# A change to a kernel

A Trainium2 kernel in raw Bass. Each change is traced through the code before it is run; then its result is given, and at the end why.

## The inputs

From the reference program:

~~~python
kernel_name = 'mk_audio_tower_d1_tok_audfeat256_r4_925321'
~~~

The reference program's inputs, by name, type and shape:

~~~text
x: float32 [128, 64, 750]
L0_tok_w: float32 [1, 64]
L0_tok_b: float32 [1]
L0_attn_w_qkv: float32 [192, 64]
L0_attn_b_qkv: float32 [192]
L0_attn_w_proj: float32 [64, 64]
L0_attn_b_proj: float32 [64]
L0_attn_scale: float32 []
L0_attn_riem_scale: float32 []
L0_attn_grassman_scale: float32 []
L0_attn_bn_gamma: float32 [24]
L0_attn_bn_beta: float32 [24]
L0_attn_bn_mean: float32 [24]
L0_attn_bn_var: float32 [24]
L0_attn_conv_w: float32 [8, 24]
L0_attn_conv_b: float32 [8]
L0_ffn_route_id: int32 [64]
L0_ffn_Wi: float32 [128, 64]
L0_ffn_bi: float32 [128]
L0_ffn_Wr: float32 [2, 16, 128, 128]
L0_ffn_br: float32 [2, 16, 128]
L0_ffn_Ws: float32 [2, 1, 128, 128]
L0_ffn_bs: float32 [2, 1, 128]
L0_ffn_Wo: float32 [64, 128]
L0_ffn_bo: float32 [64]
~~~

## The kernel

This version passes the check below. Parts that the changes do not touch are left out, as marked.

~~~python
from contextlib import ExitStack
import numpy as np
import concourse.bass as bass
import concourse.mybir as mybir
F32 = mybir.dt.float32
BF16 = mybir.dt.bfloat16
I32 = mybir.dt.int32
ALU = mybir.AluOpType
ACT = mybir.ActivationFunctionType
AX = mybir.AxisListType
B, C, T = 128, 64, 750
WIN = 8
N = (T + WIN - 1) // WIN
NP = 96
TP = N * WIN
H, D = 8, 8
PAIRS = B // 2
NT, NTAU = 6, 12
# ... lines 19 to 21 left out
CP = 4
NCH = PAIRS // CP
# ... lines 24 to 28 left out
def score_pair(pe, x_g, x_in, ps_score, k, a, n, turn):
    if n % 4 == 0:
        pe.wait_ge(x_in[a][n // 4], 16 * (turn + 1))
    for quarter in range(4):
        mm = pe.matmul(ps_score[32 * quarter:32 * quarter + 32, 0:TP // 4], k["score_w"][:, n, :],
                       x_g[:, a, n, quarter * (TP // 4):(quarter + 1) * (TP // 4)], start=(n == 0), stop=(n == GP - 1))
    return mm
def constants(nc, p, x_g, x_in, ps_score, k):
    sem = nc.semaphore
    with ExitStack() as ctx:
        param_in = ctx.enter_context(sem("param_in"))
        pool_step = ctx.enter_context(sem("pool_step"))
# ... lines 41 to 49 stand in the diff
        w_in = ctx.enter_context(nc.sbuf_tensor("w_in", [128, 4, 64], F32))
        wi_in = ctx.enter_context(nc.sbuf_tensor("wi_in", [128, 64], F32))
        wo_in = ctx.enter_context(nc.sbuf_tensor("wo_in", [64, 128], F32))
        bias_in = ctx.enter_context(nc.sbuf_tensor("bias_in", [35, 128], F32))
        cols = k["cols"]
        tokw, conv2, conv_rows = cols[:, 5:6], cols[:, 24:32], cols[:, 32:56]
        bn_col = cols[:, 8:12].rearrange("p (n v) -> p n v", n=2)
        route_f = ctx.enter_context(nc.sbuf_tensor("route_f", [1, 5, PAIRS], F32))
        ps_t = ctx.enter_context(nc.psum_tensor("ps_t", [128, 2, 512], F32))
        block = ctx.enter_context(nc.Block())
        LOADS = []
        marks = {}
        @block.sync
        def _(sp):
            def load(dst, src):
                sp.dma_start(dst, src).then_inc(param_in, 16)
                LOADS.append(1)
# ... lines 67 to 77 left out
        def _(pool):
            done = 0
            def step(ins):
                nonlocal done
                done += 1
                ins.then_inc(pool_step, 1)
                pool.wait_ge(pool_step, done)
# ... lines 85 to 94 left out
            for name in ("w_bd", "w_tok", "wi_bd", "delta_q", "mean_w"):
                step(pool.memset(k[name][:], 0.0))
                marks.setdefault("zeroed", done + 2)
            step(pool.memset(k["mask16"][:], 1.0))
# ... lines 99 to 106 stand in the diff
            m = k["mask16"][:]
            step(pool.affine_select(out=m, in_=m, compare_op=ALU.is_ge, fill=0.0, base=0,
                                    pattern=[[-8, 16]], channel_multiplier=1))
# ... lines 110 to 112 left out
            step(pool.affine_select(out=m, in_=m, compare_op=ALU.is_ge, fill=0.0, base=0,
                                    pattern=[[-2, PAIRS]], channel_multiplier=1))
            step(pool.affine_select(out=m, in_=m, compare_op=ALU.is_ge, fill=0.0, base=1,
                                    pattern=[[2, PAIRS]], channel_multiplier=-1))
            diagonal(k["delta_q"][:], 0, [[-8, 16], [-1, 8]], 1)
# ... lines 118 to 130 stand in the diff
            def step(ins):
                nonlocal done
                done += 1
                ins.then_inc(dve_step, 1)
                dve.wait_ge(dve_step, done)
            step(dve.memset(x_g[:, :, :, T:TP], 0.0))
            dve.wait_ge(param_in, 16 * n_loads)
            dve.wait_ge(pool_step, marks["score_w"])
# ... lines 139 to 152 left out
            step(dve.tensor_tensor(k["conv_const"], k["conv_const"], dot_sum[:], ALU.add))
            step(dve.tensor_scalar(k["conv1"], k["conv1"], bn_col[:, 0, 0:1], cols[:, 6:7], ALU.mult, ALU.mult))
# ... lines 155 to 178 left out
            step(dve.tensor_scalar(route_f[:, 3, :], route_f[:, 3, :], -float(EXP), None, ALU.add))
            step(dve.tensor_tensor(route_f[:, 3, :], route_f[:, 3, :], route_f[:, 1, :], ALU.mult))
            step(dve.tensor_scalar(k["route"][:, :], route_f[:, 3, :], float(EXP), None, ALU.add))
# ... lines 182 to 197 stand in the diff
            act.wait_ge(param_in, 16 * n_loads)
            for q in range(1, 2 * GROUP_LOADS):
                load_quarter(act, p["x"], x_g, x_in, q // GROUP_LOADS, q // GROUP_LOADS, q % GROUP_LOADS)
            act.wait_ge(dve_step, marks["bn"])
            act.activation(bn_rows[:, 3, :], bn_rows[:, 3, :], ACT.Sqrt).then_inc(act_step, 1)
            act.activation(bn_col[:, :, 1], bn_col[:, :, 1], ACT.Sqrt).then_inc(act_step, 1)
            act.wait_ge(pool_step, marks["pool"])
# ... lines 205 to 208 left out
        def _(pe):
            pe.wait_ge(param_in, 16 * n_loads)
            pe.wait_ge(pool_step, marks["score_w"])
            for s in range(4):
                mm = pe.transpose(ps_t[0:64, 0, s * 128:s * 128 + 128], w_in[:, s, :], k["ident"][:])
            mm = pe.transpose(ps_t[0:64, 1, 0:128], wi_in[:, :], k["ident"][:])
            for s in range(4):
                mm = pe.matmul(ps_t[64:128, 0, s * 128:s * 128 + 128], w_in[:, s, :], k["ident"][:], start=True, stop=True)
            mm.then_inc(pe_step, 1)
            pe.matmul(ps_t[64:128, 1, 0:128], wi_in[:, :], k["ident"][:], start=True, stop=True)
            pe.transpose(ps_t[:, 1, 128:192], wo_in[:, :], k["ident"][0:64, 0:64])
            pe.transpose(ps_t[:, 1, 192:227], bias_in[0:35, :], k["ident"][0:35, 0:35]).then_inc(pe_step, 1)
# ... lines 221 to 228 stand in the diff
    eng.dma_start(x_g[:, a, 4 * q:4 * q + 4, 0:T],
                  rows[:, slice(at, at + 4) if isinstance(g, int) else bass.ds(at, 4), :]).then_inc(x_in[a][q], 16)
def pool_windows(nc, x, x_g, x_in, ps_score, tokens, k):
    sem = nc.semaphore
    HP = GP // 2
    with ExitStack() as ctx:
        names = ("lo_zero scores_done scores_out maxima shifted exps sums_done inv_done weights_done hi_done rest_done "
                 "mid_done mid_moved lo_done spread_done even_done odd_out odd_done odd_pooled")
        s = {n: ctx.enter_context(sem("p_" + n)) for n in names.split()}
        soft = ctx.enter_context(nc.sbuf_tensor("soft", [64, N // 2, WIN], F32))
# ... lines 239 to 356 left out
                    dve.tensor_reduce(stat[:, 0, :], soft[:], AX.X, ALU.max).then_inc(s["maxima"], 1)
                    dve.wait_ge(s["maxima"], i + 1)
                    dve.tensor_tensor(soft[:], soft[:], over(stat[:, 0, :]), ALU.subtract).then_inc(s["shifted"], 1)
# ... lines 360 to 387 left out
def span(c, n):
    return slice(c * n, c * n + n) if isinstance(c, int) else bass.ds(c * n, n)
def staggered(eng, count, stages):
    last = max(lag for lag, _ in stages)
    def edge(c):
        for lag, part in stages:
# ... lines 394 to 404 left out
def later(c, behind):
    return not isinstance(c, int) or c >= behind
def centre(nc, x_cm, xc, rstd_t, width, k, o_cm=None):
    sem = nc.semaphore
# ... lines 409 to 412 left out
        sq = ctx.enter_context(nc.sbuf_tensor(tag + "sq", [128, 2, CP, width], F32))
# ... lines 414 to 482 left out
def project(nc, xc, rstd_t, gram, v_dram, top_dram, k):
    sem = nc.semaphore
    with ExitStack() as ctx:
# ... lines 486 to 491 left out
        gram_done = ctx.enter_context(sem("gram_done"))
        gram_out = ctx.enter_context(sem("gram_out"))
        stored = [ctx.enter_context(sem(f"stored{a}")) for a in range(2)]
# ... lines 495 to 497 left out
        tok = ctx.enter_context(nc.sbuf_tensor("tok", [96, 2, CP, 2, 192], F32))
        ps_rstd = ctx.enter_context(nc.psum_tensor("ps_rstd", [128, 512], F32))
        ps_tok = ctx.enter_context(nc.psum_tensor("ps_tok", [96, CP, 512], F32))
        ps_gram = ctx.enter_context(nc.psum_tensor("ps_gram", [128, 512], F32))
        block = ctx.enter_context(nc.Block())
        W = CP * NP
        def flat(view):
            return view.rearrange("p r m -> p (r m)")
        @block.sync
# ... lines 507 to 514 stand in the diff
                c = twice * 2
# ... lines 516 to 522 stand in the diff
                pe.wait_ge(masked, c + 1)
                pe.wait_ge(xn_done, c)
# ... lines 525 to 532 left out
            def grams(c, a):
                pe.wait_ge(gram_out, c)
                pe.wait_ge(tok_out, CP * (c + 1))
                for r in range(CP):
                    for b in range(2):
                        for j in range(4):
                            rows = tok[0:N, a, r, b, 32 * j:32 * j + 32]
                            mm = pe.matmul(ps_gram[32 * j:32 * j + 32, 64 * r + 32 * b:64 * r + 32 * b + 32], rows, rows,
# ... lines 541 to 547 left out
        def _(act):
            def keep(c, a):
                act.wait_ge(xn_done, c + 1)
                act.activation(xc[:, span(c, CP), :], xn[:, a], ACT.Copy).then_inc(xn_kept, 1)
            staggered(act, NCH, [(0, keep)])
        @block.vector
        def _(dve):
            def normed(c, a):
                dve.wait_ge(rstd_done, c + 1)
                if later(c, 2):
                    dve.wait_ge(tok_done, CP * (c - 1))
                    dve.wait_ge(xn_kept, c - 1)
                dve.tensor_tensor(xn[:, a], xc[:, span(c, CP), :], ps_rstd[:, 0:W].rearrange("p (r m) -> p r m", r=CP),
# ... lines 561 to 567 stand in the diff
                    dve.tensor_tensor(tok[:, a, r].rearrange("p b f -> p (b f)"), ps_tok[:, r, 0:384],
                                      k["bias_row"][:].rearrange("p b f -> p (b f)"), ALU.add).then_inc(tok_out, 1)
            def grams_out(c, a):
                dve.wait_ge(gram_done, c + 1)
                dve.tensor_tensor(own[:, a], ps_gram[:, 0:256].rearrange("p (b g e) -> p b e g", g=4, e=D),
                                  k["mask4"][:].unsqueeze(1).unsqueeze(1).broadcast_to([128, 2 * CP, D, 4]), ALU.mult).then_inc(gram_out, 1)
# ... lines 574 to 576 left out
def orthogonalise(nc, p, gram, m_t, top_dram, xn, q_cm, k_cm, k):
    sem = nc.semaphore
    KH = 2 * H
    with ExitStack() as ctx:
        top_in = ctx.enter_context(sem("top_in"))
        aug_zero = ctx.enter_context(sem("aug_zero"))
        turned = ctx.enter_context(sem("turned"))
        top_turned = ctx.enter_context(sem("top_turned"))
        dve_step = ctx.enter_context(sem("dve_step"))
# ... lines 586 to 594 left out
        top = ctx.enter_context(nc.sbuf_tensor("top", [128, D, KH, D], F32))
        rows = ctx.enter_context(nc.sbuf_tensor("head_rows", [128, KH, D, D], F32))
# ... lines 597 to 609 left out
        marks = {}
# ... lines 611 to 644 left out
            def step(ins):
                count(ins)
                dve.wait_ge(dve_step, done)
# ... lines 648 to 710 left out
        def _(pe):
# ... lines 712 to 722 left out
            for n, (l, lo, hi) in enumerate(EXPERT_BANKS):
# ... lines 724 to 729 left out
                if lo == EXP:
                    pe.matmul(bank, wr_in[:, l, EXP, :], k["ident"][:], start=True, stop=False)
                    mm = pe.matmul(bank, k["ident"][:], k["ident"][:], start=False, stop=True)
                else:
                    pe.matmul(bank, k["ident"][:], k["ffn_w"][:, EXP:EXP + 1, l, 0:HID].broadcast_to([128, hi - lo, HID]),
                              start=True, stop=False, skip_group_check=True)
                    for e in range(lo, hi):
                        mm = pe.matmul(bank[:, HID * (e - lo):HID * (e - lo) + HID], wr_in[:, l, e, :], k["ident"][:],
                                       start=False, stop=True, skip_group_check=True)
                mm.then_inc(experts_done, 1)
            pe.wait_ge(dve_step, marks["m"])
            for d in range(D):
                mm = pe.transpose(ps_turn[:, 2 + d // 4, 128 * (d % 4):128 * (d % 4) + 128],
                                  m_sum[:, d].rearrange("p b h e -> p (b h e)"), k["ident"][:])
                if d % 4 == 3:
                    mm.then_inc(m_turned, 1)
EXPERT_BANKS = [(l, EXP, EXP + 1) for l in range(LAYERS)] + [(l, e, e + 4) for l in range(LAYERS) for e in range(0, EXP, 4)]
DIAG_STEP = 2 + 6 * (D - 1) + 1
# ... lines 748 to 816 stand in the diff
                blocked(0, key).then_inc(s["keys_ready"], 1)
# ... lines 818 to 1005 stand in the diff
    sem = nc.semaphore
    with ExitStack() as ctx:
        names = ("masked rstd_done xn_done hid_done hid_out sel_done lay_done even_out odd_out "
                 "wo_done summed turned row_out")
        s = {n: ctx.enter_context(sem("f_" + n)) for n in names.split()}
        stored = [ctx.enter_context(sem(f"out_stored{a}")) for a in range(2)]
        def sb(name, shape):
            return ctx.enter_context(nc.sbuf_tensor(name, shape, F32))
# ... lines 1014 to 1018 left out
        rows = sb("rows", [N, 2, CP, 2 * C])
# ... lines 1020 to 1111 left out
        def _(dve):
# ... lines 1113 to 1127 left out
            def odd(c, a):
                for u in range(1, 2 * CP, 2):
# ... lines 1130 to 1133 left out
                    dve.tensor_scalar(hid[:, l + 1, :, r, :], ps[:, LAYER_BANKS[r], 0:2 * N].rearrange("p (b n) -> p b n", b=2),
                                      w_sel[:, a, r, l, HID:HID + 1], 0.0, ALU.add, ALU.max).then_inc(s["odd_out"], 1)
            staggered(dve, NCH, [(1, hidden_out), (2, residual), (0, normed), (1, odd)])
def audio_layer(nc, p, out, debug=None):
    with ExitStack() as ctx:
        def sb(name, shape, dt=F32):
            return ctx.enter_context(nc.sbuf_tensor(name, shape, dt))
        cols = sb("cols", [128, 56])
        k = {
            "ident": sb("ident", [128, 128]), "mask4": sb("mask4", [128, 4]),
                        "mean_w": sb("mean_w", [128, 128]), "w_bd": sb("w_bd", [128, 4, 128]), "w_tok": sb("w_tok", [128, 2, 192]),
            "pair_mask": sb("pair_mask", [128, PAIRS]), "batch_sel": sb("batch_sel", [128, 128]),
# ... lines 1146 to 1159 stand in the diff
            k["score_w"] = first.enter_context(nc.sbuf_tensor("score_w", [128, GP, 32], F32))
            k["pair_sel"] = first.enter_context(nc.sbuf_tensor("pair_sel", [128, 2, GP, 128], BF16))
            ps_score = first.enter_context(nc.psum_tensor("ps_score", [128, 512], F32))
            x_in = [[first.enter_context(nc.semaphore(f"x_in{a}{q}")) for q in range(GROUP_LOADS)] for a in range(2)]
            constants(nc, p, x_g, x_in, ps_score, k)
            pool_windows(nc, p["x"], x_g, x_in, ps_score, tokens, k)
        with nc.sbuf_tensor("q_cm", [128, PAIRS, NP], F32) as q_cm, nc.sbuf_tensor("k_cm", [128, PAIRS, NP], F32) as k_cm, \
                nc.sbuf_tensor("m_t", [128, PAIRS, D], F32) as m_t, nc.sbuf_tensor("rstd_t", [128, NP], F32) as rstd_t:
            with nc.sbuf_tensor("gram", [128, B, D], F32) as gram:
                with nc.sbuf_tensor("xc", [128, PAIRS, NP], F32) as xc:
# ... lines 1170 to 1175 left out
def laid_out(given):
    g = {name.replace("L0_", "").replace("attn_", "").replace("ffn_", ""): np.asarray(a) for name, a in given.items()}
    def col(a):
# ... lines 1179 to 1182 left out
    columns = [
        np.tile(g["b_qkv"].reshape(3, C).T, (2, 1)),
        np.tile(col(g["b_proj"]), (2, 1)),
        np.repeat(col(g["tok_b"]), 128, axis=0),
        np.tile(col(g["tok_w"]), (2, 1)),
        np.repeat(col(g["scale"]), 128, axis=0),
# ... lines 1189 to 1199 left out
    rows = [np.tile(g["b_qkv"], 2), g["bn_gamma"], g["bn_beta"], g["bn_mean"], g["bn_var"]]
# ... lines 1201 to 1221 left out
~~~

## The check

Each version is built for the chip and then run in the instruction-level simulator with its race detector on. The run must end, and the outputs must be finite and agree with the reference within bounds. A version can fail by a data race, a semaphore race, a deadlock, NaN or inf, wrong values, a read of memory that it has not written, or a refusal by the build. The simulator fills memory that was never written with NaN and refuses most reads of bytes that still belong to an earlier tile.

## Change 1, to the kernel above

~~~diff
--- before.py
+++ after.py
@@ -41,9 +41,9 @@
         dve_step = ctx.enter_context(sem("dve_step"))
         act_step = ctx.enter_context(sem("act_step"))
         pe_step = ctx.enter_context(sem("pe_step"))
-        upper_done = ctx.enter_context(sem("upper_done"))
+        heads_done = ctx.enter_context(sem("heads_done"))
         ones = ctx.enter_context(nc.sbuf_tensor("ones", [128, 1], F32))
-        upper = ctx.enter_context(nc.sbuf_tensor("upper", [128, 1], F32))
+        mix_rows = ctx.enter_context(nc.sbuf_tensor("mix_rows", [128, 64], F32))
         row_sel = ctx.enter_context(nc.sbuf_tensor("row_sel", [128, 2, 32], F32))
         bn_rows = ctx.enter_context(nc.sbuf_tensor("bn_rows", [128, 4, 24], F32))
         dot_sum = ctx.enter_context(nc.sbuf_tensor("dot_sum", [128, 1], F32))
@@ -99,8 +99,6 @@
             step(pool.memset(k["pair_mask"][:], 1.0))
             step(pool.memset(k["ln_eps"][:], LN_EPS))
             step(pool.memset(ones[:], 1.0))
-            step(pool.memset(upper[0:64, :], 0.0))
-            step(pool.memset(upper[64:128, :], 1.0))
             for b in range(2):
                 q = slice(64 * b, 64 * b + 64)
                 step(pool.memset(k["mean_w"][q, q], 1.0 / C))
@@ -118,13 +116,12 @@
             for quarter in range(4):
                 diagonal(row_sel[32 * quarter:32 * quarter + 32, quarter % 2, :], 0, [[-1, 32]], 1)
             marks["pool"] = done
-            pool.wait_ge(upper_done, 1)
+            pool.wait_ge(heads_done, 1)
             for t in range(NT):
-                step(pool.tensor_tensor(k["vmask"][:, t, :], k["hmask"][:], (ones if t < 4 else upper)[:, 0:1].broadcast_to([128, H]), ALU.mult))
-            for n, t in enumerate((0, 4)):
-                step(pool.tensor_tensor(k["den_w"][:, n, :].rearrange("p (o d) -> p o d", o=8),
-                                        k["vmask"][:, t, :].unsqueeze(2).broadcast_to([128, 8, 8]),
-                                        ones[:].unsqueeze(2).broadcast_to([128, 8, 8]), ALU.mult))
+                step(pool.tensor_copy(k["vmask"][:, t, :], k["hmask"][:]))
+            step(pool.tensor_tensor(k["den_w"][:].rearrange("p (o d) -> p o d", o=8),
+                                    k["hmask"][:].unsqueeze(2).broadcast_to([128, 8, 8]),
+                                    ones[:].unsqueeze(2).broadcast_to([128, 8, 8]), ALU.mult))
         @block.vector
         def _(dve):
             done = 0
@@ -182,16 +179,19 @@
             dve.wait_ge(pool_step, marks["pool"])
             step(dve.tensor_reduce(k["delta"][:], k["delta_q"][:].rearrange("p q m -> p m q"), AX.X, ALU.add))
             step(dve.tensor_tensor(k["hmask"][:], k["mask16"][:, 0:8], k["mask16"][:, 8:16], ALU.add))
-            step(dve.tensor_tensor(upper[:], upper[:], k["delta"][:, 7:8], ALU.mult))
-            step(dve.tensor_scalar(upper[:], upper[:], -1.0, 1.0, ALU.mult, ALU.add))
-            dve.sem_inc(upper_done, 1)
+            dve.sem_inc(heads_done, 1)
+            step(dve.tensor_tensor(k["hmask4"][:], k["hmask"][:, 0:4], k["hmask"][:, 4:8], ALU.add))
+            step(dve.tensor_scalar(k["pad_col"][:], k["delta"][:, 7:8], PAD_GAP, None, ALU.mult))
             for b in range(2):
                 step(dve.tensor_reduce(k["batch_sel"][:, 64 * b:64 * b + 1], k["ident"][:, b:128:2], AX.X, ALU.add))
                 step(dve.tensor_copy(k["batch_sel"][:, 64 * b + 1:64 * b + 64], k["batch_sel"][:, 64 * b:64 * b + 1].broadcast_to([128, 63])))
             step(dve.tensor_reduce(k["mask4"][:], k["mask16"][:].rearrange("p (j g) -> p g j", g=4), AX.X, ALU.add))
-            step(dve.tensor_tensor(k["mix_w"][:].rearrange("p (o m) -> p o m", o=8),
+            step(dve.tensor_tensor(mix_rows[:].rearrange("p (o m) -> p o m", o=8),
                                    conv2.unsqueeze(2).broadcast_to([128, 8, 8]),
                                    k["delta"][:].unsqueeze(1).broadcast_to([128, 8, 8]), ALU.mult))
+            marks["mix_rows"] = done
+            dve.wait_ge(pe_step, 3)
+            step(dve.tensor_copy(k["mix_w"][:], ps_t[:, 1, 256:320]))
         @block.scalar
         def _(act):
             load_quarter(act, p["x"], x_g, x_in, 0, 0, 0)
@@ -221,8 +221,14 @@
             pe.wait_ge(dve_step, marks["x"])
             for n in range(GP):
                 score_pair(pe, x_g, x_in, ps_score, k, 0, n, 0)
+            pe.wait_ge(dve_step, marks["mix_rows"])
+            for quarter, source in enumerate((0, 2, 1, 3)):
+                mm = pe.matmul(ps_t[32 * quarter:32 * quarter + 32, 1, 256:320], k["ident"][:, 32 * source:32 * source + 32], mix_rows[:],
+                               start=True, stop=True)
+            mm.then_inc(pe_step, 1)
 GROUP_LOADS = GP // 4
 AHEAD_STEPS = 10
+PAD_GAP = 1e30
 def load_quarter(eng, x, x_g, x_in, g, a, q):
     rows = x.rearrange("b f t -> (b f) t").rearrange("(n p) t -> p n t", p=128)
     at = g * GP + 4 * q
@@ -507,8 +513,9 @@
         def _(sp):
             def store(c, a):
                 sp.wait_ge(tok_out, CP * (c + 1))
-                sp.dma_start(v_dram[bass.ds(c * 2 * CP, 2 * CP)].rearrange("b m f -> m b f"),
-                             tok[:, a].rearrange("p r b f -> p (r b) f")[:, :, 128:192]).then_inc(stored[a], 16)
+                for mi in range(2):
+                    sp.dma_start(v_dram[bass.ds(c * 2 * CP, 2 * CP), mi].rearrange("b j f -> j b f"),
+                                 tok[mi:96:2, a].rearrange("p r b f -> p (r b) f")[:, :, 128:192]).then_inc(stored[a], 16)
                 sp.dma_start(top_dram[bass.ds(c * 2 * CP, 2 * CP)].rearrange("b m f -> m b f"),
                              tok[0:8, a].rearrange("p r b f -> p (r b) f")[:, :, 0:128]).then_inc(stored[a], 16)
             with sp.Fori(0, (NCH) // 2) as twice:
@@ -516,7 +523,7 @@
                 store(c, 0)
                 store(c + 1, 1)
             for a in range(2):
-                sp.wait_ge(stored[a], 32 * NCH // 2)
+                sp.wait_ge(stored[a], 48 * NCH // 2)
         @block.tensor
         def _(pe):
             def spread(c, a):
@@ -561,7 +568,7 @@
                                   ALU.mult).then_inc(xn_done, 1)
             def rows_out(c, a):
                 if later(c, 2):
-                    dve.wait_ge(stored[a], 16 * (c - a))
+                    dve.wait_ge(stored[a], 24 * (c - a))
                     dve.wait_ge(gram_done, c - 1)
                 for r in range(CP):
                     dve.wait_ge(tok_done, CP * c + r + 1)
@@ -748,69 +755,71 @@
 def attend(nc, q_cm, k_cm, m_t, o_cm, v_dram, k):
     sem = nc.semaphore
     N2 = 2 * N
+    A_AT, B_AT = 512 - 5 * N, 1024 - N
     with ExitStack() as ctx:
-        names = ("q_zero q_ready m_ready keys_ready turned_ready v_ready kt_done kt_out dots_done squared mixed keys_used "
-                 "max_done max_turned max_ready max_spread max_out sub_done exp_done sum_done av_done inv_done out_done blk_zero r_done")
+        names = ("m_ready keys_ready turned_ready mix_ready v_ready kt_done kt_out dots_done squared mixed keys_used "
+                 "max_done max_turned max_heads max_ready max_spread shift_done sub_done exp_done sum_done av_done inv_done out_done")
         s = {n: ctx.enter_context(sem(n)) for n in names.split()}
         v_in = [ctx.enter_context(sem(f"v_in{a}")) for a in range(2)]
+        q_in = [ctx.enter_context(sem(f"q_in{a}")) for a in range(2)]
         def sb(name, shape):
             return ctx.enter_context(nc.sbuf_tensor(name, shape, F32))
         m_blk = sb("m_blk", [128, 2, 16, D])
-        k_blk = sb("k_blk", [128, 2, NTAU, 2, H, 8])
-        k_mix = sb("k_mix", [128, 2, NT, 2, H, 8])
+        k_blk = sb("k_blk", [128, 2, NTAU, 2, 4, 8])
+        k_mix = sb("k_mix", [128, 2, NTAU, H, 8])
         v_rep = sb("v_rep", [128, 2, 2, NT * C])
         v_blk = sb("v_blk", [128, 2, 2, NT, C])
         k_turn = sb("k_turn", [128, 2, NP])
-        q_z = sb("q_z", [128, 2, N2])
-        sq = sb("sq", [128, 6, 2 * N2])
-        top = sb("row_max", [128, N2])
-        top16 = sb("row_max16", [N, 2, 2, H])
-        top_e = sb("row_max_e", [N, 2, H, 8])
-        shift = sb("shift", [128, N2])
-        prob = sb("prob", [128, NT, N2])
-        sums = sb("sums", [128, 2, N2])
+        q_st = sb("q_st", [128, 2, N])
+        sq = sb("sq", [128, 2, 2, NT, N])
+        top = sb("row_max", [128, 2, N])
+        top_o = sb("row_max_o", [N, 2, H])
+        top_e = sb("row_max_e", [N, 2, 2, H, 8])
+        shift = sb("shift", [128, 2, N])
+        prob = sb("prob", [128, 2, 2, NT, N])
+        sums = sb("sums", [128, 2, N])
         inv = sb("inv", [128, N])
-        ps_dot = ctx.enter_context(nc.psum_tensor("ps_dot", [128, 2, 512], F32))
+        ps_dot = ctx.enter_context(nc.psum_tensor("ps_dot", [128, 2, 2, 512], F32))
         ps_a = ctx.enter_context(nc.psum_tensor("ps_a", [128, 3, 512], F32))
-        ps_x = ctx.enter_context(nc.psum_tensor("ps_x", [128, 512], F32))
-        ps_b = ctx.enter_context(nc.psum_tensor("ps_b", [128, 512], F32))
-        ps_o = ctx.enter_context(nc.psum_tensor("ps_o", [128, 512], F32))
+        ps_m = ctx.enter_context(nc.psum_tensor("ps_m", [128, 512], F32))
+        AV_AT, DEN_AT, KT_AT = 256, 256 + N, 4 * N
         block = ctx.enter_context(nc.Block())
         def steps(eng, step):
-            step(0, 0, False, True)
-            step(1, 1, True, True)
+            step(0, 0, False, False, True)
+            step(1, 1, True, False, True)
             with eng.Fori(1, PAIRS // 2 - 1) as twice:
-                step(2 * twice, 0, True, True)
-                step(2 * twice + 1, 1, True, True)
-            step(PAIRS - 2, 0, True, True)
-            step(PAIRS - 1, 1, True, False)
+                step(2 * twice, 0, True, True, True)
+                step(2 * twice + 1, 1, True, True, True)
+            step(PAIRS - 2, 0, True, True, True)
+            step(PAIRS - 1, 1, True, True, False)
         @block.sync
         def _(sp):
             def load(i, a):
-                if not isinstance(i, int):
+                if later(i, 2):
+                    sp.wait_ge(s["keys_used"], i - 1)
+                sp.dma_start(q_st[:, a, :], q_cm[:, span(i, 1), 0:N].rearrange("p i n -> p (i n)")).then_inc(q_in[a], 16)
+                if later(i, 2):
                     sp.wait_ge(s["v_ready"], i - 1)
                 for b in range(2):
-                    src = v_dram[span(2 * i + b, 1)].rearrange("b (mj mi t) f -> mi mj (b t f)", mi=2, t=NT)
+                    src = v_dram[span(2 * i + b, 1)].rearrange("b mi (mj t) f -> mi mj (b t f)", t=NT)
                     for mi in range(2):
                         sp.dma_start(v_rep[64 * mi:64 * mi + 64, a, b, :], src[mi].unsqueeze(0).broadcast_to([8, 8, NT * C])).then_inc(v_in[a], 16)
             load(0, 0)
             load(1, 1)
-            with sp.Fori(1, (PAIRS) // 2) as twice:
-                i = twice * 2
-                load(i, 0)
-                load(i + 1, 1)
+            with sp.Fori(1, PAIRS // 2) as twice:
+                load(2 * twice, 0)
+                load(2 * twice + 1, 1)
         @block.gpsimd
         def _(pool):
             def build(i, a, n):
                 pool.tensor_tensor(m_blk[:, a], m_t[:, span(i, 1), :].broadcast_to([128, 16, D]),
                                    k["mask16"][:].unsqueeze(2).broadcast_to([128, 16, D]), ALU.mult).then_inc(s["m_ready"], 1)
-                if not (isinstance(i, int) and i < 2):
+                if later(i, 2):
                     pool.wait_ge(s["keys_used"], i - 1)
                 key = k_cm[:, span(i, 1), :].rearrange("p i (mj tau) -> p (i tau) mj", tau=NTAU)
-                heads = k["hmask"][:].unsqueeze(1).unsqueeze(3)
                 def blocked(kind, view):
-                    return pool.tensor_tensor(k_blk[:, a, :, kind], view.unsqueeze(2).broadcast_to([128, NTAU, H, 8]),
-                                              heads.broadcast_to([128, NTAU, H, 8]), ALU.mult)
+                    return pool.tensor_tensor(k_blk[:, a, :, kind], view.unsqueeze(2).broadcast_to([128, NTAU, 4, 8]),
+                                              k["hmask4"][:].unsqueeze(1).unsqueeze(3).broadcast_to([128, NTAU, 4, 8]), ALU.mult)
                 def turned():
                     pool.wait_ge(s["kt_out"], i + 1)
                     blocked(1, k_turn[:, a].rearrange("p (mj tau) -> p tau mj", tau=NTAU)).then_inc(s["turned_ready"], 1)
@@ -818,188 +827,196 @@
                 first = isinstance(i, int) and i == 0
                 if first:
                     turned()
-                for mi in range(2):
-                    pool.tensor_tensor(k_mix[:, a, :, mi], key[:, NT * mi:NT * mi + NT].unsqueeze(2).broadcast_to([128, NT, H, 8]),
-                                       k["conv1"].unsqueeze(1).unsqueeze(3).broadcast_to([128, NT, H, 8]), ALU.mult).then_inc(s["keys_ready"], 1)
+                pool.tensor_tensor(k_mix[:, a], key.unsqueeze(2).broadcast_to([128, NTAU, H, 8]),
+                                   k["conv1"].unsqueeze(1).unsqueeze(3).broadcast_to([128, NTAU, H, 8]), ALU.mult).then_inc(s["mix_ready"], 1)
                 if not first:
                     turned()
                 pool.wait_ge(v_in[a], 64 * (n + 1))
-                if not (isinstance(i, int) and i < 2):
+                if later(i, 2):
                     pool.wait_ge(s["av_done"], i - 1)
                 for b in range(2):
-                    mm = pool.tensor_tensor(v_blk[:, a, b].rearrange("p t (o d) -> p (t o) d", o=H),
+                    vb = pool.tensor_tensor(v_blk[:, a, b].rearrange("p t (o d) -> p (t o) d", o=H),
                                             v_rep[:, a, b].rearrange("p (t o d) -> p (t o) d", o=H, t=NT),
                                             k["vmask"][:].rearrange("p t o -> p (t o)").unsqueeze(2).broadcast_to([128, NT * H, D]), ALU.mult)
-                mm.then_inc(s["v_ready"], 1)
+                vb.then_inc(s["v_ready"], 1)
             build(0, 0, 0)
             build(1, 1, 0)
-            with pool.Fori(1, (PAIRS) // 2) as twice:
-                i = twice * 2
-                build(i, 0, twice)
-                build(i + 1, 1, twice)
+            with pool.Fori(1, PAIRS // 2) as twice:
+                build(2 * twice, 0, twice)
+                build(2 * twice + 1, 1, twice)
         @block.tensor
         def _(pe):
             def turn_keys(i, a):
                 pe.wait_ge(s["m_ready"], i + 1)
-                pe.wait_ge(s["kt_out"], i)
-                pe.matmul(ps_x[:, 256:256 + NP], m_blk[:, a].rearrange("p q d -> p (q d)"), k_cm[:, span(i, 1), :],
+                if later(i, 1):
+                    pe.wait_ge(s["squared"], 3 * i - 1)
+                pe.matmul(ps_dot[:, a, 0, KT_AT:KT_AT + NP], m_blk[:, a].rearrange("p q d -> p (q d)"), k_cm[:, span(i, 1), :],
                           start=True, stop=True).then_inc(s["kt_done"], 1)
-            def soft(prev, a, part):
-                if part == 0:
-                    pe.wait_ge(s["max_done"], prev + 1)
-                    for b in range(2):
-                        mm = pe.transpose(ps_x[0:N, 128 * b:128 * b + 128], top[:, N * b:N * b + N], k["ident"][:])
-                    mm.then_inc(s["max_turned"], 1)
-                if part == 1:
-                    pe.wait_ge(s["max_ready"], prev + 1)
+            def dots(i, a, g):
+                if g == 0:
+                    pe.wait_ge(q_in[a], 16 * ((i - a) // 2 + 1) if isinstance(i, int) else 8 * (i - a) + 16)
+                    pe.wait_ge(s["keys_ready"], i + 1)
+                    pe.wait_ge(s["turned_ready"], i + 1)
+                if later(i, 1) or g == 2:
+                    pe.wait_ge(s["squared"], 3 * i + g - 1)
+                for t2 in range(2):
                     for mi in range(2):
                         for b in range(2):
-                            mm = pe.matmul(ps_b[64 * mi:64 * mi + 64, N * b:N * b + N], top_e[:, b].rearrange("p o m -> p (o m)"),
-                                           k["ident"][0:N, 0:N], start=True, stop=True)
-                    mm.then_inc(s["max_spread"], 1)
-                if part == 2:
-                    pe.wait_ge(s["exp_done"], prev + 1)
-                    pe.wait_ge(s["v_ready"], prev + 1)
-                    pe.wait_ge(s["out_done"], prev)
-                    for t in range(NT):
-                        for b in range(2):
-                            pe.matmul(ps_o[64 * b:64 * b + 64, 0:N], v_blk[:, a, b, t, :], prob[:, t, N * b:N * b + N],
-                                      start=(t == 0), stop=(t == NT - 1))
-                    pe.wait_ge(s["sum_done"], prev + 1)
-                    for n in range(2):
-                        for b in range(2):
-                            mm = pe.matmul(ps_o[64 * b:64 * b + 64, NP:NP + N], k["den_w"][:, n, :], sums[:, n, N * b:N * b + N],
-                                           start=(n == 0), stop=(n == 1))
-                    mm.then_inc(s["av_done"], 1)
-            def step(i, a, has_prev, has_next):
-                prev = i - 1
-                pe.wait_ge(s["q_ready"], i + 1)
-                pe.wait_ge(s["keys_ready"], 3 * i + 1)
-                pe.wait_ge(s["turned_ready"], i + 1)
-                for g in range(6):
-                    j, mi = divmod(g, 2)
-                    if has_prev or g >= 2:
-                        pe.wait_ge(s["squared"], 6 * i + g - 1)
-                    for t in (2 * j, 2 * j + 1):
-                        mm = pe.matmul(ps_dot[:, g % 2, N2 * (t % 2):N2 * (t % 2) + N2],
-                                       k_blk[:, a, mi * NT + t].rearrange("p k h m -> p (k h m)"), q_z[:, a, :], start=True, stop=True)
-                    mm.then_inc(s["dots_done"], 1)
-                    if has_prev and g == 0:
-                        soft(prev, 1 - a, 0)
-                    if has_prev and g == 2:
-                        soft(prev, 1 - a, 1)
-                    if has_next and g == 3:
-                        turn_keys(i + 1, 1 - a)
+                            for hg in range(2):
+                                rows = slice(64 * b + 32 * hg, 64 * b + 32 * hg + 32)
+                                col = N * (2 * mi + t2)
+                                mm = pe.matmul(ps_dot[64 * hg:64 * hg + 64, (a + g) % 2, b, col:col + N],
+                                               k_blk[rows, a, 2 * (2 * g + t2) + mi].rearrange("p k h m -> p (k h m)"),
+                                               q_st[rows, a, :], start=True, stop=True)
+                mm.then_inc(s["dots_done"], 1)
+            def turn_max(prev):
+                for b in range(2):
+                    pe.wait_ge(s["max_done"], 2 * prev + b + 1)
+                    mm = pe.transpose(ps_m[0:N, 128 * b:128 * b + 128], top[:, b, :], k["ident"][:])
+                mm.then_inc(s["max_turned"], 1)
+            def spread_max(prev):
+                pe.wait_ge(s["max_ready"], prev + 1)
+                for b in range(2):
+                    mm = pe.matmul(ps_m[:, N * b:N * b + N], top_e[:, b].rearrange("n mi o m -> n (mi o m)"), k["ident"][0:N, 0:N], start=True, stop=True, is_transpose=True)
+                mm.then_inc(s["max_spread"], 1)
+            def attended(j, a, last):
+                pe.wait_ge(s["exp_done"], 2 * j + 2)
+                pe.wait_ge(s["v_ready"], j + 1)
+                pe.wait_ge(s["shift_done"], j + (1 if last else 2))
+                pe.wait_ge(s["out_done"], j)
+                for t in range(NT):
+                    for b in range(2):
+                        pe.matmul(ps_m[64 * b:64 * b + 64, AV_AT:AV_AT + N], v_blk[:, a, b, t, :], prob[:, a, b, t, :],
+                                  start=(t == 0), stop=(t == NT - 1))
+            def denominators(j, nxt):
+                pe.wait_ge(s["sum_done"], 2 * j + 2)
+                if nxt is not None:
+                    logits_free(nxt)
+                for b in range(2):
+                    mm = pe.matmul(ps_m[64 * b:64 * b + 64, DEN_AT:DEN_AT + N], k["den_w"][:], sums[:, b, :], start=True, stop=True)
+                mm.then_inc(s["av_done"], 1)
+            def logit_bank(b, t):
+                if b == 0:
+                    return ps_a[:, t // 5, A_AT + N * t - 512 * (t // 5):A_AT + N * t - 512 * (t // 5) + N]
+                return ps_a[:, 2 if t else 1, N * (t - 1) if t else 512 - N:(N * t) if t else 512]
+            def logits_free(i):
+                if later(i, 1):
+                    pe.wait_ge(s["sub_done"], i)
+                pe.wait_ge(s["mix_ready"], i + 1)
+            def mixing(i, a):
+                for n in range(NT):
+                    for b in range(2):
+                        t = (5, 0, 1, 2, 3, 4)[n] if b == 0 else (1, 2, 3, 4, 5, 0)[n]
+                        for mi in range(2):
+                            mm = pe.matmul(logit_bank(b, t)[64 * mi:64 * mi + 64], k_mix[64 * b:64 * b + 64, a, 2 * t + mi].rearrange("p o m -> p (o m)"),
+                                           q_st[64 * b:64 * b + 64, a, :], start=(t == (5, 1)[b] or (b, t) == (0, 0)), stop=False, skip_group_check=True)
+                mm.then_inc(s["keys_used"], 1)
+                pe.wait_ge(s["squared"], 3 * i + 3)
+                for mi in range(2):
+                    q = slice(64 * mi, 64 * mi + 64)
+                    pe.matmul(bass.AP(ps_a[q].tensor, ps_a[q].offset + 512, [[3 * 512, 64], [512 - N, 2], [1, N]]), k["mix_w"][:],
+                              bass.AP(sq[:].tensor, sq[:, mi, 0, 5, :].offset, [[4 * NT * N, 128], [N * (NT - 5), 2], [1, N]]),
+                              start=False, stop=True, skip_group_check=True)
+                for b in range(2):
+                    for mi in range(2):
+                        mm = pe.matmul(ps_a[64 * mi:64 * mi + 64, 2 * b, (A_AT, 0)[b]:(512, 5 * N)[b]], k["mix_w"][:],
+                                       sq[:, mi, b, b:b + 5, :], start=False, stop=True, skip_group_check=True)
+                    mm.then_inc(s["mixed"], 1)
+            def step(i, a, has_prev, has_prev2, has_next):
+                dots(i, a, 0)
                 if has_prev:
-                    pe.wait_ge(s["sub_done"], prev + 1)
-                pe.wait_ge(s["keys_ready"], 3 * (i + 1))
-                for j in range(3):
-                    for t in (2 * j, 2 * j + 1):
-                        mm = pe.matmul(ps_a[:, j, N2 * (t % 2):N2 * (t % 2) + N2], k_mix[:, a, t].rearrange("p q o m -> p (q o m)"),
-                                       q_z[:, a, :], start=(t % 2 == 0), stop=False, skip_group_check=True)
-                mm.then_inc(s["keys_used"], 1)
-                for j in range(3):
-                    for mi in range(2):
-                        pe.wait_ge(s["squared"], 6 * i + 2 * j + mi + 1)
-                        mm = pe.matmul(ps_a[64 * mi:64 * mi + 64, j, 0:2 * N2], k["mix_w"][:], sq[:, 2 * j + mi, :],
-                                       start=False, stop=True, skip_group_check=True)
-                mm.then_inc(s["mixed"], 1)
+                    turn_max(i - 1)
+                dots(i, a, 1)
                 if has_prev:
-                    soft(prev, 1 - a, 2)
+                    spread_max(i - 1)
+                dots(i, a, 2)
+                if has_next:
+                    turn_keys(i + 1, 1 - a)
+                if has_prev2:
+                    attended(i - 2, a, False)
+                    denominators(i - 2, i)
+                else:
+                    logits_free(i)
+                mixing(i, a)
             turn_keys(0, 0)
             steps(pe, step)
-            soft(PAIRS - 1, 1, 0)
-            soft(PAIRS - 1, 1, 1)
-            soft(PAIRS - 1, 1, 2)
+            turn_max(PAIRS - 1)
+            spread_max(PAIRS - 1)
+            attended(PAIRS - 2, 0, False)
+            denominators(PAIRS - 2, None)
+            attended(PAIRS - 1, 1, True)
+            denominators(PAIRS - 1, None)
         @block.scalar
         def _(act):
             def turned_out(i, a):
                 act.wait_ge(s["kt_done"], i + 1)
-                if not (isinstance(i, int) and i < 2):
+                if later(i, 2):
                     act.wait_ge(s["turned_ready"], i - 1)
-                act.activation(k_turn[:, a, :], ps_x[:, 256:256 + NP], ACT.Copy).then_inc(s["kt_out"], 1)
-            def shift_out(prev):
-                act.wait_ge(s["max_spread"], prev + 1)
-                act.wait_ge(s["sub_done"], prev)
-                act.activation(shift[:], ps_b[:, 0:N2], ACT.Identity, bias=k["conv_const"]).then_inc(s["max_out"], 1)
-            def exps(prev):
+                act.activation(k_turn[:, a, :], ps_dot[:, a, 0, KT_AT:KT_AT + NP], ACT.Copy).then_inc(s["kt_out"], 1)
+            def exps(prev, a):
                 act.wait_ge(s["sub_done"], prev + 1)
-                act.activation(prob[:], prob[:], ACT.Exp, bias=k["conv_const"]).then_inc(s["exp_done"], 1)
-            def step(i, a, has_prev, has_next):
-                for g in range(6):
-                    if has_prev and g == 0:
-                        act.wait_ge(s["mixed"], i)
-                    act.wait_ge(s["dots_done"], 6 * i + g + 1)
-                    act.activation(sq[:, g, :], ps_dot[:, g % 2, 0:2 * N2], ACT.Square).then_inc(s["squared"], 1)
-                    if has_prev and g == 2:
-                        shift_out(i - 1)
-                    if has_next and g == 3:
-                        turned_out(i + 1, 1 - a)
+                for b in range(2):
+                    act.activation(prob[:, a, b], prob[:, a, b], ACT.Exp, bias=k["conv_const"]).then_inc(s["exp_done"], 1)
+            def step(i, a, has_prev, has_prev2, has_next):
+                for g in range(3):
+                    if g == 0 and has_prev:
+                        act.wait_ge(s["mixed"], 2 * i)
+                    act.wait_ge(s["dots_done"], 3 * i + g + 1)
+                    act.activation(sq[:, :, :, 2 * g:2 * g + 2, :].rearrange("p mi b t n -> p b mi (t n)"),
+                                   ps_dot[:, (a + g) % 2, :, 0:4 * N].rearrange("p b (mi n) -> p b mi n", mi=2), ACT.Square).then_inc(s["squared"], 1)
+                if has_next:
+                    turned_out(i + 1, 1 - a)
                 if has_prev:
-                    exps(i - 1)
+                    exps(i - 1, 1 - a)
             turned_out(0, 0)
             steps(act, step)
-            shift_out(PAIRS - 1)
-            exps(PAIRS - 1)
+            exps(PAIRS - 1, 1)
         @block.vector
         def _(dve):
-            def queries(i, a):
-                if not (isinstance(i, int) and i < 2):
-                    dve.wait_ge(s["keys_used"], i - 1)
+            def maxima(prev):
+                dve.wait_ge(s["max_turned"], prev)
                 for b in range(2):
-                    q = slice(64 * b, 64 * b + 64)
-                    cp = dve.tensor_copy(q_z[q, a, N * b:N * b + N], q_cm[q, span(i, 1), 0:N])
-                cp.then_inc(s["q_ready"], 1)
-            def maxima(prev):
-                dve.wait_ge(s["mixed"], prev + 1)
-                dve.wait_ge(s["max_turned"], prev)
-                dve.tensor_reduce(top[:], ps_a[:, :, 0:2 * N2].rearrange("p j (t n) -> p n j t", t=2), AX.XY, ALU.max).then_inc(s["max_done"], 1)
+                    dve.wait_ge(s["mixed"], 2 * prev + b + 1)
+                    view = bass.AP(ps_a[:].tensor, (A_AT, B_AT)[b], [[3 * 512, 128], [1, N], [N, NT]])
+                    dve.tensor_reduce(top[:, b, :], view, AX.X, ALU.max).then_inc(s["max_done"], 1)
                 dve.wait_ge(s["max_turned"], prev + 1)
-                dve.tensor_reduce(top16[:].rearrange("p b m o -> p (b m o)"), ps_x[0:N, 0:256].rearrange("p (q m) -> p q m", m=8),
-                                  AX.X, ALU.max).then_inc(s["r_done"], 1)
-                dve.wait_ge(s["r_done"], prev + 1)
                 dve.wait_ge(s["max_spread"], prev)
-                dve.tensor_tensor(top_e[:], top16[:, :, 0].unsqueeze(3).broadcast_to([N, 2, H, 8]),
-                                  top16[:, :, 1].unsqueeze(3).broadcast_to([N, 2, H, 8]), ALU.max).then_inc(s["max_ready"], 1)
-            def output(i):
-                dve.wait_ge(s["av_done"], i + 1)
-                dve.reciprocal(inv[:], ps_o[:, NP:NP + N]).then_inc(s["inv_done"], 1)
-                dve.wait_ge(s["inv_done"], i + 1)
-                dve.tensor_tensor(o_cm[:, span(i, 1), 0:N].rearrange("p i n -> p (i n)"), ps_o[:, 0:N], inv[:], ALU.mult).then_inc(s["out_done"], 1)
-            def shifted(prev, first=False):
-                dve.wait_ge(s["max_out"], prev + 1)
-                dve.wait_ge(s["av_done"], prev)
-                dve.tensor_tensor(prob[:].rearrange("p (j t) n -> p j t n", t=2), ps_a[:, :, 0:2 * N2].rearrange("p j (t n) -> p j t n", t=2),
-                                  shift[:].unsqueeze(1).unsqueeze(1).broadcast_to([128, 3, 2, N2]), ALU.subtract).then_inc(s["sub_done"], 1)
-            def sums_of(prev):
-                dve.wait_ge(s["exp_done"], prev + 1)
-                dve.tensor_reduce(sums[:, 0, :], prob[:, 0:4, :].rearrange("p t n -> p n t"), AX.X, ALU.add)
-                dve.tensor_tensor(sums[:, 1, :], prob[:, 4, :], prob[:, 5, :], ALU.add).then_inc(s["sum_done"], 1)
-            def step(i, a, has_prev, has_next):
+                dve.tensor_reduce(top_o[:], ps_m[0:N, 0:256].rearrange("p (b mi o m) -> p b o mi m", b=2, mi=2, o=H), AX.XY, ALU.max).then_inc(s["max_heads"], 1)
+                dve.wait_ge(s["max_heads"], prev + 1)
+                for b in range(2):
+                    spread = dve.tensor_copy(top_e[:, b], top_o[:, b].unsqueeze(1).unsqueeze(3).broadcast_to([N, 2, H, 8]))
+                spread.then_inc(s["max_ready"], 1)
+            def shifted(prev, a):
+                dve.wait_ge(s["max_spread"], prev + 1)
+                dve.tensor_scalar(shift[:].rearrange("p b n -> p (b n)"), ps_m[:, 0:N2], k["conv_const"], None, ALU.add).then_inc(s["shift_done"], 1)
+                dve.wait_ge(s["shift_done"], prev + 1)
+                if later(prev, 2):
+                    dve.wait_ge(s["av_done"], prev - 1)
+                dve.tensor_tensor(prob[:, a, :, 0:5, :], bass.AP(ps_a[:].tensor, A_AT, [[3 * 512, 128], [B_AT - A_AT, 2], [N, 5], [1, N]]),
+                                  shift[:].unsqueeze(2).broadcast_to([128, 2, 5, N]), ALU.subtract)
+                dve.scalar_tensor_tensor(out=prob[:, a, :, 5, :], in0=bass.AP(ps_a[:].tensor, A_AT + 5 * N, [[3 * 512, 128], [B_AT - A_AT, 2], [1, N]]),
+                                         scalar=k["pad_col"][:], in1=shift[:], op0=ALU.subtract, op1=ALU.subtract).then_inc(s["sub_done"], 1)
+            def output(j):
+                dve.wait_ge(s["av_done"], j + 1)
+                dve.reciprocal(inv[:], ps_m[:, DEN_AT:DEN_AT + N]).then_inc(s["inv_done"], 1)
+                dve.wait_ge(s["inv_done"], j + 1)
+                dve.tensor_tensor(o_cm[:, span(j, 1), 0:N].rearrange("p i n -> p (i n)"), ps_m[:, AV_AT:AV_AT + N], inv[:], ALU.mult).then_inc(s["out_done"], 1)
+            def sums_of(prev, a):
+                for b in range(2):
+                    dve.wait_ge(s["exp_done"], 2 * prev + b + 1)
+                    dve.tensor_reduce(sums[:, b, :], prob[:, a, b].rearrange("p t n -> p n t"), AX.X, ALU.add).then_inc(s["sum_done"], 1)
+            def step(i, a, has_prev, has_prev2, has_next):
                 if has_prev:
                     maxima(i - 1)
-                if has_next:
-                    queries(i + 1, 1 - a)
-                if has_prev:
-                    shifted(i - 1)
-                    if has_prev == "two":
+                    shifted(i - 1, 1 - a)
+                    if has_prev2:
                         output(i - 2)
-                    sums_of(i - 1)
-            dve.memset(q_z[:], 0.0).then_inc(s["q_zero"], 1)
-            dve.wait_ge(s["q_zero"], 1)
-            queries(0, 0)
-            step(0, 0, False, True)
-            step(1, 1, True, True)
-            with dve.Fori(1, (PAIRS) // 2 - 1) as twice:
-                i = twice * 2
-                step(i, 0, "two", True)
-                step(i + 1, 1, "two", True)
-            step(PAIRS - 2, 0, "two", True)
-            step(PAIRS - 1, 1, "two", False)
+                    sums_of(i - 1, 1 - a)
+            steps(dve, step)
             maxima(PAIRS - 1)
-            shifted(PAIRS - 1)
+            shifted(PAIRS - 1, 1)
             output(PAIRS - 2)
-            sums_of(PAIRS - 1)
+            sums_of(PAIRS - 1, 1)
             output(PAIRS - 1)
 LAYER_BANKS = (4, 5, 1, 2)
 def feed_forward(nc, h1, xc, rstd_t, out, k):
@@ -1146,14 +1163,15 @@
             "wi_bd": sb("wi_bd", [128, 2, HID]), "wo_t": sb("wo_t", [128, C]), "mask16": sb("mask16", [128, 16]),
             "delta_q": sb("delta_q", [128, 16, 8]), "delta": sb("delta", [128, 8]), "hmask": sb("hmask", [128, 8]),
             "mix_w": sb("mix_w", [128, 64]), "cols": cols, "conv1": cols[:, 16:24], "conv_const": cols[:, 12:13],
-            "vmask": sb("vmask", [128, NT, H]), "den_w": sb("den_w", [128, 2, 64]), "tok_bias": cols[:, 4:5],
+            "vmask": sb("vmask", [128, NT, H]), "den_w": sb("den_w", [128, 64]), "tok_bias": cols[:, 4:5],
+            "hmask4": sb("hmask4", [128, 4]), "pad_col": sb("pad_col", [128, 1]),
             "qkv_bias": cols[:, 0:3], "proj_bias": cols[:, 3:4], "ln_eps": sb("ln_eps", [128, 1]),
             "bias_row": sb("bias_row", [96, 2, 192]), "out_bias": cols[:, 13:14],
             "ffn_w": sb("ffn_w", [128, EXP + 1, LAYERS, HID + 1]), "ffn_bias": sb("ffn_bias", [128, 35]),
             "route_in": sb("route_in", [1, PAIRS], I32), "route": sb("route", [1, PAIRS], I32),
         }
         tokens = sb("tokens", [128, PAIRS, NP])
-        v_dram = nc.dram_tensor("v_rows", (B, NP, C), F32).ap()
+        v_dram = nc.dram_tensor("v_rows", (B, 2, NP // 2, C), F32).ap()
         top_dram = nc.dram_tensor("top_rows", (B, D, 2 * C), F32).ap()
         with ExitStack() as first:
             x_g = first.enter_context(nc.sbuf_tensor("x_g", [128, 2, GP, TP], F32))
~~~

### Trace

**Step 1. Hunks in order.**
- `constants`: `upper` becomes `mix_rows` and `upper_done` becomes `heads_done`. The two `upper` memsets go. `vmask` becomes a copy of `hmask`. `den_w` shrinks to [128, 64].
- DVE tail: adds `hmask4`, `pad_col`, `marks["mix_rows"]`, a wait on `pe_step` 3, and `mix_w` copied from `ps_t[:, 1, 256:320]`.
- PE tail: four matmuls permute `mix_rows`; `PAD_GAP` is added.
- `project`: the v store becomes two DMAs over `tok[mi:96:2]`; `stored` counts become 48 and 24.
- `attend`: new names, semaphores and tiles. PSUM becomes `ps_dot` 4 banks, `ps_a` 3, `ps_m` 1. All five engines' programs are rewritten, with AV two steps behind.
- `audio_layer`: `den_w`, `hmask4`, `pad_col`, and a `v_dram` shape with a parity axis.

**Step 2. Constants: order and values.**
Does `pe_step` 3 mean the new matmuls? The printed PE lines increment at the four `ps_t[64:128, 0, ...]` matmuls (1), at the `bias_in` transpose (2), and now at the last permuting matmul (3). PE writes land in issue order, so 3 covers all four.

Can DVE and PE block each other? PE waits on `marks["mix_rows"]`, recorded before DVE's own wait. PE's earlier `score_pair` waits need only loads issued by ACT. There is no cycle.

Rows: `mix_rows` is ordered (kind, head, mj), and the new order is (half, kind, 4 heads, mj). Sources (0, 2, 1, 3) give exactly that. `heads_done` follows a `step` that waited for `hmask`, so Pool's copies read finished bytes.

**Step 3. `project` counts.**
Each store adds 3·16 = 48 to `stored[a]`. `rows_out` at c=2, a=0 waits 24·2 = 48. At c=3, a=1 it waits 24·2 = 48. At c=14 it waits 336 = 7·48. The end wait is 48·16/2 = 384 = 8 stores. `tok` slot a is not refilled before the full count, so these agree.

Token m = 2j+mi with j = 6mj+t gives tau = 2t+mi, which matches `k_blk[..., 2 * (2 * g + t2) + mi]`.

**Step 4. `attend` PSUM layout.**
N = 94, `A_AT` = 42, `B_AT` = 930, `KT_AT` = 376. The b=0 logits run 42..606: bank 0, with t=5 in bank 1 at 0..94. The b=1 logits run 930..1494: t=0 in bank 1 at 418..512, the rest in bank 2.

Does a late `start` clear a live partial sum? Starts occur at (0,5) in bank 1, (1,1) in bank 2 and (0,0) in bank 0, each first in its bank for its 64 partitions. Later t values find clear bits and overwrite, as the PSUM page of the Trainium skill describes. The `sq` matmuls then add. Bank 1 is shared but has only one starter, so no sum is lost.

The first `mixed` increment follows the bank 0 and bank 1 writes, so DVE's read for b=0 does not meet PE's writes to bank 2.

**Step 5. `ps_dot` reuse.**
`dots(i, a, g)` uses half (a+g)%2. For i=2: g=0 waits `squared` 5 (step 1's g=1), g=1 waits 6, g=2 waits 7. These are the previous `dots` users of those halves. `turn_keys(3, 1)` waits `squared` 8, which frees half 1. ACT's `turned_out` reads that half, and `dots(3, 1, 0)` waits `turned_ready` 4. No collision appears.

The 32-row tiles: for one bank b, each half `hg` writes its own 64 partitions, so two row tiles never share a quadrant there.

**Step 6. First trips, semaphore by semaphore.**
Pool `build(0)`: `m_ready`=1, `keys_ready`=1, `turned` needs `kt_out` 1. PE's `turn_keys(0, 0)` before `steps` gives `kt_done` 1, and ACT gives `kt_out` 1. Then `mix_ready`=1 and `v_ready`=1.

Pool `build(1)`: `m_ready`=2, `keys_ready`=2, `mix_ready`=2. `turned` needs `kt_out` 2, which comes from `turn_keys(1, 1)` in PE step 0 after `dots(0, 0, 2)`. That is met. `v_ready`=2.

PE step 0: dots, `turn_keys(1)`, `logits_free(0)` (`mix_ready` 1), mixing; `keys_used`=1.

PE step 1 has `has_prev2` False: dots, `turn_max(0)`, `spread_max(0)`, then `turn_keys(2, 0)`, which needs `m_ready` 3.

Pool `build(2)`, the first `Fori` trip: `m_ready`=3, waits `keys_used` 1 (met), `keys_ready`=3, `mix_ready`=3, `turned` with `kt_out` 3 from `turn_keys(2)`. Step 1 can therefore finish, and `turned_ready` reaches 3.

**Step 7. The end of `build(2)` against PE step 2.**
Can Pool finish `build(2)`? Next it runs
`pool.wait_ge(s["av_done"], i - 1)`
under `later(i, 2)`. With i = 2 this needs `av_done` ≥ 1. The only increment of `av_done` is `mm.then_inc(s["av_done"], 1)` in `denominators`. Step 0 and step 1 receive `has_prev2` False, so the first call is `denominators(0, 2)` in PE step 2.

PE step 2's order is `dots(2,0,0)`, `turn_max(1)`, `dots 1`, `spread_max(1)`, `dots 2`, then
`turn_keys(i + 1, 1 - a)`
and only afterwards `attended(i - 2, a, False)` and `denominators(i - 2, i)`.

`turn_keys(3, 1)` begins with `pe.wait_ge(s["m_ready"], i + 1)`, that is `m_ready` ≥ 4.

Who provides the fourth `m_ready`? It is incremented once per `build`, on the `m_blk` product. Builds 0, 1 and 2 give 3; the fourth is the first instruction of `build(3)`. In Pool's program that comes after the `av_done` wait in `build(2)`.

So Pool waits for `av_done` 1 before it can reach `m_ready` 4, and PE waits for `m_ready` 4 before it can reach `av_done` 1.

**Step 8. Can anything break that cycle?**
Every line of `build` is printed, including the `blocked(0, key)` line between the hunks, and none gives another `m_ready`. `later` returns True for a `Fori` index, so the wait is not skipped on the first trip. PE executes its waits in program order, so `attended(0)` cannot pass `turn_keys(3)`.

The removed code avoided this: `soft(prev, 1 - a, 2)` ran AV of pair i-1 in step i, so AV(0) was finished in step 1, before `turn_keys(3)` was reached. The new two-step lag moved AV(0) behind it, while Pool's wait stayed at `i - 1`.

Others then stall too: ACT at `turned_out(3, 1)` on `kt_done` 4, and DVE at `output(0)` on `av_done` 1.

**Step 9. Remaining places.**
Padding: tokens 94 and 95 have mj=7, t=5 and either mi. `pad_col` at `delta[:, 7:8]` subtracted for t=5 sends them to about -1e30, whose exponential is 0.

The operands of `scalar_tensor_tensor` are one PSUM tensor and one SBUF tensor, which VectorE allows. PSUM totals 8 banks. `top_o`'s reduce input has four free dimensions, which fits the 4-D operand layout.

**Step 10. Weighing.**
No earlier data fault was found in the printed lines. The Pool and PE cycle at pair 2 is certain on every schedule, because both waits precede the increments they need in program order. The forecast is that the run stops in `attend`, with PE waiting on `m_ready` and Pool on `av_done`.

Verdict before the run: it deadlocks (chance of passing: 3 in 100).

### Result

The version failed with a data race.

~~~text
PsumBankConflict: PSUM bank conflict (core 0): PE WRITE(ps_a) and the earlier PE WRITE(ps_a) both use PSUM bank 5, partitions 0-31, and nothing orders them: the earlier instruction is PE instruction #1344 and engine PE is only synchronized with PE instructions through #1326. PSUM collision: two Tensor Engine matmuls from different row tiles (stationary operands at SBUF partitions 0 and 64, tiling mode 64x64) write the same PSUM bank quadrant (partitions 0-63 and 0-63) without ordering. The PE array runs different row tiles of one tiling mode concurrently; on trn2 this is NRT error 1004 (PSUM_COLLISION) at 4 or more fp32 columns per matmul and silently wrong sums at 1-2 columns.
Prior Instruction I-3136 :  PE Matmult wait:S[mix_ready]>=1 out=[dt.float32@ps_a_set+512:[[1536, 64], [1, 94]]] in=[dt.float32@q_st_set:[[188, 64], [1, 94]], dt.float32@k_mix_set+640:[[1536, 64], [1, 64]]] start_tensor_calc=True stop_tensor_calc=False tile_size=(64, 64) tile_position=(0, 0) 
Current Instruction I-3158 :  PE Matmult out=[dt.float32@ps_a_set+930:[[1536, 64], [1, 94]]] in=[dt.float32@q_st_set+12032:[[188, 64], [1, 94]], dt.float32@k_mix_set+98304:[[1536, 64], [1, 64]]] start_tensor_calc=False stop_tensor_calc=False tile_size=(64, 64) tile_position=(64, 0) 
~~~

## Trying a fix

Both writes come from `mixing` at pair 0. The earlier one, at `ps_a` 512, is (b=0, t=5, mi=0) on row tile 0. The current one, at 930 = 1024 - 94, is (b=1, t=0, mi=0) on row tile 64. Both lie in `ps_a`'s second bank, bank 5, and write partitions 0-63. The new split of stationary operands by `64 * b` set this off: issue order does not separate row tiles of one mode. Twelve 94-column blocks in three banks make the halves share a bank, so here a wait or an explicit drain must separate them. Steps 7 and 8 also name a deadlock at pair 2: `turn_keys(3, 1)` precedes `denominators(0, 2)`. The repair must free `v_blk` first; moving `turn_keys` keeps the two-step lag.

~~~diff
--- before.py
+++ after.py
@@ -758,5 +758,5 @@
     A_AT, B_AT = 512 - 5 * N, 1024 - N
     with ExitStack() as ctx:
-        names = ("m_ready keys_ready turned_ready mix_ready v_ready kt_done kt_out dots_done squared mixed keys_used "
+        names = ("m_ready keys_ready turned_ready mix_ready v_ready kt_done kt_out dots_done squared mixed keys_used edge_done "
                  "max_done max_turned max_heads max_ready max_spread shift_done sub_done exp_done sum_done av_done inv_done out_done")
         s = {n: ctx.enter_context(sem(n)) for n in names.split()}
@@ -908,7 +908,11 @@
                     for b in range(2):
                         t = (5, 0, 1, 2, 3, 4)[n] if b == 0 else (1, 2, 3, 4, 5, 0)[n]
+                        if (b, t) == (1, 0):
+                            pe.wait_ge(s["edge_done"], i + 1)
                         for mi in range(2):
                             mm = pe.matmul(logit_bank(b, t)[64 * mi:64 * mi + 64], k_mix[64 * b:64 * b + 64, a, 2 * t + mi].rearrange("p o m -> p (o m)"),
                                            q_st[64 * b:64 * b + 64, a, :], start=(t == (5, 1)[b] or (b, t) == (0, 0)), stop=False, skip_group_check=True)
+                        if (b, t) == (0, 5):
+                            mm.then_inc(s["edge_done"], 1)
                 mm.then_inc(s["keys_used"], 1)
                 pe.wait_ge(s["squared"], 3 * i + 3)
@@ -931,6 +935,4 @@
                     spread_max(i - 1)
                 dots(i, a, 2)
-                if has_next:
-                    turn_keys(i + 1, 1 - a)
                 if has_prev2:
                     attended(i - 2, a, False)
@@ -938,4 +940,6 @@
                 else:
                     logits_free(i)
+                if has_next:
+                    turn_keys(i + 1, 1 - a)
                 mixing(i, a)
             turn_keys(0, 0)
~~~

`edge_done` rises once per pair, after both (0, 5) matmuls, so waiting for `i + 1` orders row tile 64 behind row tile 0 in bank 5. With `turn_keys` after `denominators`, `av_done` 1 releases Pool before PE asks for `m_ready` 4; ACT's `exps(i - 1)` is not needed by `attended(i - 2)`, so no new cycle appears. The remaining risks are the 128-row `mix_w` matmuls following 64-row tiles without a wait, and values never yet reached. Chance of passing: 80 in 100.

The patched version passed the check.

The run confirms that the check accepts `edge_done` and the moved `turn_keys` together; neither was run alone, and the patched version was not run on a chip. The wait cures the race. "The repair must free `v_blk` first" is too strong: `m_blk` does not need `v_blk`, so by the printed waits issuing the next pair's `m_blk` product ahead of Pool's `av_done` wait should also do. Given up: `turned_out(i + 1)`, with `exps(i - 1)` behind it, now follows `denominators(i - 2, i)`.

## Why change 1 failed

The rule, in the message and on the PSUM page of the Trainium skill: different row tiles of one tiling mode may not write one bank quadrant at the same time, and software must order them. Before the change each `k_mix` operand spanned all 128 partitions, so there was one row tile.

A chip is unclear (not run): a true overlap would mean error 1004, but matmuls start and complete in program order, and with twenty-one between, this pair probably does not overlap.

The trace in hindsight. Step 4 stopped short. It saw that b=0 t=5 and b=1 t=0 meet in one bank and asked only whether a `start` clears a live sum: "Bank 1 is shared but has only one starter, so no sum is lost." Order between the two writers was assumed. Step 5 even applied the row-tile test, but only to `ps_dot`. Step 10's "No earlier data fault" therefore missed one that is met in step 0 of `attend`, and its forecast of where the run stops was wrong.

The deadlock of steps 7 and 8 holds on the printed code, though no run reached it: Pool's `av_done` wait in `build(2)` precedes the fourth `m_ready`, which PE needs before `denominators(0, 2)`. The race came first.

To carry over. When a change splits matmuls into row tiles, list for every PSUM bank and quadrant which row tiles write it, and look for a completion wait or an explicit drain between different ones of one tiling mode; disjoint columns and correct `start` flags do not replace it.
